# A change to a kernel

A Trainium2 kernel in Tile for eight cores. Each change is traced through the code before it is run; then its result is given, and at the end why.

## The reference

~~~python
import numpy as np
import jax
import jax.numpy as jnp
def _softmax(x, axis=-1):
    return jax.nn.softmax(x, axis=axis)
def _gelu(x):
    return jax.nn.gelu(x, approximate=True)
def _silu(x):
    return jax.nn.silu(x)
def _sigmoid(x):
    return jax.nn.sigmoid(x)
def _layernorm(x, axis=-1, eps=1e-05):
    m = jnp.mean(x, axis=axis, keepdims=True)
    v = jnp.var(x, axis=axis, keepdims=True)
    return (x - m) / jnp.sqrt(v + eps)
def _scatter_add(tgt, idx, src, axis=0):
    return tgt.at[idx].add(src)
def _segment_sum(src, seg, n):
    return jax.ops.segment_sum(src, seg, n)
kernel_name = 'mk_xattn_seq_d1_seqx_r8_172d52'
def setup_float32(seed: int=0):
    np.random.seed(seed)
    _w = jnp.asarray
    def _rec_inputs():
        import jax
        import jax.numpy as jnp
        _rk = jax.random.key(0)
        x = 7.22e-05 + 1 * jax.random.normal(jax.random.fold_in(_rk, 1), (8, 100, 128), jnp.float32)
        _lenS = 100 - jax.random.randint(jax.random.fold_in(_rk, 7), (8,), 0, max(1, 100 // 4) + 1, jnp.int32)
        _lenS2 = 1444 - jax.random.randint(jax.random.fold_in(_rk, 8), (8,), 0, max(1, 1444 // 4) + 1, jnp.int32)
        _ctx_1024P = jax.random.normal(jax.random.fold_in(_rk, 11), (8, 16, 128), jnp.float32)
        _ctx_1024c = jax.random.dirichlet(jax.random.fold_in(_rk, 511), 0.3 * jnp.ones((16,), jnp.float32), (8, 1444))
        _ctx_1024t = jnp.einsum('bsk,bkd->bsd', _ctx_1024c, _ctx_1024P)
        _ctx_1024t = _ctx_1024t * jax.lax.rsqrt(jnp.mean(jnp.square(_ctx_1024t)) + 1e-12) * 0.953939
        ctx_1024 = 4.13588e-05 + 0.999923 * (_ctx_1024t + 0.3 * jax.random.normal(jax.random.fold_in(_rk, 611), (8, 1444, 128), jnp.float32))
        return (x, ctx_1024)
    x, ctx_1024 = _rec_inputs()
    def _L0_xattn_setup():
        import jax, jax.numpy as jnp
        import numpy as np
        N_HEAD, M_DIM, K_DIM, V_DIM = (16, 128, 64, 64)
        LN_EPS = 1e-05
        key = jax.random.key(0)
        ks = jax.random.split(key, 10)
        B, L = (4, 256)
        q = jax.random.normal(ks[0], (B, L, M_DIM), dtype=jnp.float32)
        k = jax.random.normal(ks[1], (B, L, M_DIM), dtype=jnp.float32)
        v = jax.random.normal(ks[2], (B, L, M_DIM), dtype=jnp.float32)
        s = 1.0 / np.sqrt(M_DIM)
        W_qs = jax.random.normal(ks[3], (M_DIM, N_HEAD * K_DIM), dtype=jnp.float32) * s
        W_ks = jax.random.normal(ks[4], (M_DIM, N_HEAD * K_DIM), dtype=jnp.float32) * s
        W_vs = jax.random.normal(ks[5], (M_DIM, N_HEAD * V_DIM), dtype=jnp.float32) * s
        fc_w = jax.random.normal(ks[6], (N_HEAD * V_DIM, M_DIM), dtype=jnp.float32) * (1.0 / np.sqrt(N_HEAD * V_DIM))
        fc_b = jnp.zeros((M_DIM,), dtype=jnp.float32)
        ln_g = jnp.ones((M_DIM,), dtype=jnp.float32)
        ln_b = jnp.zeros((M_DIM,), dtype=jnp.float32)
        return {'q': q, 'k': k, 'v': v, 'W_qs': W_qs, 'W_ks': W_ks, 'W_vs': W_vs, 'fc_w': fc_w, 'fc_b': fc_b, 'ln_g': ln_g, 'ln_b': ln_b}
    _L0_xattn_all = _L0_xattn_setup()
    _L0_xattn_in = {k: v for k, v in _L0_xattn_all.items() if k in ('W_qs', 'W_ks', 'W_vs', 'fc_w', 'fc_b', 'ln_g', 'ln_b')}
    del _L0_xattn_all
    return {'x': x, 'ctx_1024': ctx_1024, 'L0_xattn_W_qs': _L0_xattn_in['W_qs'], 'L0_xattn_W_ks': _L0_xattn_in['W_ks'], 'L0_xattn_W_vs': _L0_xattn_in['W_vs'], 'L0_xattn_fc_w': _L0_xattn_in['fc_w'], 'L0_xattn_fc_b': _L0_xattn_in['fc_b'], 'L0_xattn_ln_g': _L0_xattn_in['ln_g'], 'L0_xattn_ln_b': _L0_xattn_in['ln_b']}
def reference_float32(x, ctx_1024, L0_xattn_W_qs, L0_xattn_W_ks, L0_xattn_W_vs, L0_xattn_fc_w, L0_xattn_fc_b, L0_xattn_ln_g, L0_xattn_ln_b):
    import jax
    import jax.numpy as jnp
    def _L0_xattn_ref(q, k, v, W_qs, W_ks, W_vs, fc_w, fc_b, ln_g, ln_b):
        import jax, jax.numpy as jnp
        import numpy as np
        N_HEAD, M_DIM, K_DIM, V_DIM = (16, 128, 64, 64)
        LN_EPS = 1e-05
        B, Lq, _ = q.shape
        residual = q
        qh = (q @ W_qs).reshape(B, Lq, N_HEAD, K_DIM)
        kh = (k @ W_ks).reshape(B, k.shape[1], N_HEAD, K_DIM)
        vh = (v @ W_vs).reshape(B, v.shape[1], N_HEAD, V_DIM)
        temperature = np.power(K_DIM, 0.5).astype(np.float32)
        attn = jnp.einsum('bqhd,bkhd->bhqk', qh, kh) / temperature
        attn = jax.nn.softmax(attn, axis=-1)
        out = jnp.einsum('bhqk,bkhd->bqhd', attn, vh).reshape(B, Lq, N_HEAD * V_DIM)
        out = out @ fc_w + fc_b
        x = out + residual
        mu = jnp.mean(x, axis=-1, keepdims=True)
        var = jnp.mean(jnp.square(x - mu), axis=-1, keepdims=True)
        return (x - mu) * jax.lax.rsqrt(var + LN_EPS) * ln_g + ln_b
    x = _L0_xattn_ref(x, ctx_1024, ctx_1024, L0_xattn_W_qs, L0_xattn_W_ks, L0_xattn_W_vs, L0_xattn_fc_w, L0_xattn_fc_b, L0_xattn_ln_g, L0_xattn_ln_b)
    return x
_drawn_inputs = setup_float32
def setup_float32(seed=0):
    import zlib
    import numpy as np
    out = dict(_drawn_inputs(seed))
    spreads = {'L0_xattn_fc_b': (0.0, 0.1), 'L0_xattn_ln_g': (1.0, 0.2), 'L0_xattn_ln_b': (0.0, 0.1)}
    factors = {}
    for name, (base, spread) in spreads.items():
        noise = np.random.default_rng([zlib.crc32(name.encode()), seed]).standard_normal(out[name].shape)
        drawn = base * np.exp(spread * noise) if base else spread * noise
        out[name] = jnp.asarray(drawn.astype(out[name].dtype))
    for name, factor in factors.items():
        out[name] = (out[name] * factor).astype(out[name].dtype)
    return out
def setup_inputs():
    return {k: jnp.asarray(v).astype(jnp.bfloat16) for k, v in setup_float32(0).items()}
def reference(**inputs):
    out = reference_float32(**{k: v.astype(jnp.float32) for k, v in inputs.items()})
    return jax.tree.map(lambda v: v.astype(jnp.bfloat16), out)
~~~

## The kernel

This version passes the check below.

~~~python
import concourse.bass as bass
import concourse.tile as tile
from concourse import mybir
from concourse.masks import make_identity
BF = mybir.dt.bfloat16
F32 = mybir.dt.float32
AF = mybir.ActivationFunctionType
ALU = mybir.AluOpType
PSUM = bass.MemoryType.PSUM
ET = mybir.EngineType
NQ, LK, D, H = 100, 1444, 128, 16
NB, REM = 11, 36
MAIN = NB * 128
LIM = 60.0
def input_shard_spec():
    b = ("core_a", "core_b", "hbm")
    return {"x": (b, None, None), "ctx_1024": (b, None, None)}
def kernel(tc, ins, outs):
    nc = tc.nc
    out = outs[0]
    x, ctx = ins["x"], ins["ctx_1024"]
    wq, wk, wv, fc = (ins["L0_xattn_" + n] for n in ("W_qs", "W_ks", "W_vs", "fc_w"))
    fcb, lng, lnb = (ins["L0_xattn_" + n] for n in ("fc_b", "ln_g", "ln_b"))
    PE, ACT, DVE, POOL = nc.tensor, nc.scalar, nc.vector, nc.gpsimd
    with (
        tc.tile_pool(name="sb", bufs=1) as sb,
        tc.tile_pool(name="pp", bufs=4) as pp,
        tc.tile_pool(name="wk", bufs=2) as wkp,
        tc.tile_pool(name="lnp", bufs=4) as lnp,
        tc.tile_pool(name="fbp", bufs=2) as fbp,
        tc.tile_pool(name="psS", bufs=4, space=PSUM) as psS,
        tc.tile_pool(name="psO", bufs=2, space=PSUM) as psO,
        tc.tile_pool(name="psM", bufs=2, space=PSUM) as psM,
    ):
        x_sb = sb.tile([NQ, D], BF, name="x_sb")
        wk_sb = sb.tile([128, 256], BF, name="wk_sb")
        wkT1 = sb.tile([128, 6, 128], BF, name="wkT1")
        ctxT0 = sb.tile([128, 4, 128], BF, name="ctxT0")
        ctxT1 = sb.tile([128, 1, 896], BF, name="ctxT1")
        ctxT2 = sb.tile([128, 2, 128], BF, name="ctxT2")
        wq_sb = [sb.tile([128, n], BF, name=f"wq_sb{n}") for n in (256, 768)]
        wv_sb = sb.tile([128, 1024], BF, name="wv_sb")
        fc_sb = sb.tile([128, 8, D], BF, name="fc_sb")
        c_sb = [sb.tile([128, n, D], BF, name=f"c_sb{n}") for n in (4, NB - 4)]
        ca_sb = sb.tile([128, D], BF, name="ca_sb")
        cb_sb = sb.tile([128, D], BF, name="cb_sb")
        fcb_sb = sb.tile([128, D], BF, name="fcb_sb")
        wvz = sb.tile([128, 8, 2, 128], BF, name="wvz")
        half = [sb.tile([128, 128], BF, name=f"half{i}") for i in range(2)]
        g_sb = sb.tile([NQ, D], BF, name="g_sb")
        b_sb = sb.tile([NQ, D], BF, name="b_sb")
        ident = sb.tile([128, 128], BF, name="ident")
        center = sb.tile([128, D], BF, name="center")
        fc_c = sb.tile([128, 8, D], BF, name="fc_c")
        fcb_c = sb.tile([128, D], BF, name="fcb_c")
        fsum = sb.tile([128, 9], F32, name="fsum")
        fmean = sb.tile([128, 8, 1], F32, name="fmean")
        ones = sb.tile([128, 128], BF, name="ones")
        warm = sb.tile([128, 512], BF, name="warm")
        eps = sb.tile([NQ, 1], F32, name="eps")
        bd0 = [sb.tile([128, 2, NQ], BF, name=f"bd0{pr}") for pr in range(2)]
        bd = [None] + [sb.tile([128, 2, 2, NQ], BF, name=f"bd{q}") for q in range(1, 4)]
        keys = (slice(0, 512), slice(512, MAIN))
        ctx_g = [ctx[0, r, :].rearrange("(p j) d -> p j d", p=128) for r in keys]
        nc.sync.dma_start(out=x_sb[:], in_=x[0, :, :])
        nc.sync.dma_start(out=wq_sb[0][:], in_=wq[:, 0:256])
        nc.sync.dma_start(out=c_sb[0][:], in_=ctx_g[0])
        nc.sync.dma_start_transpose(out=ctxT1[:], in_=ctx[0, keys[1], :])
        nc.sync.dma_start(out=c_sb[1][:], in_=ctx_g[1])
        nc.sync.dma_start_transpose(out=wkT1[:], in_=wk[:, 256:1024])
        with tc.manual_schedule(engines={ET.Pool, ET.DVE}):
            POOL.dma_start(out=wk_sb[:], in_=wk[:, 0:256])
            make_identity(nc, ident[:])
            DVE.memset(warm[:], 0.0)
            DVE.memset(ca_sb[:], 0.0)
            DVE.memset(cb_sb[:], 0.0)
            for pr in range(2):
                DVE.memset(bd0[pr][:], 0.0)
            DVE.memset(fcb_sb[:], 0.0)
            DVE.memset(eps[:], 1e-5)
            DVE.memset(ones[:], 1.0)
            for i in range(2):
                DVE.memset(half[i][:], 0.0)
                DVE.memset(half[i][:, 64 * i:64 * i + 64], 1.0)
            for q in range(1, 4):
                DVE.memset(bd[q][:], 0.0)
            ACT.preload_act_table_set("natural_log_exp_and_others")
            POOL.dma_start(out=ca_sb[0:REM, :], in_=ctx[0, MAIN:LK, :])
            POOL.dma_start(out=cb_sb[64:64 + REM, :], in_=ctx[0, MAIN:LK, :])
            POOL.dma_start(out=wq_sb[1][:], in_=wq[:, 256:1024])
            POOL.dma_start(out=wv_sb[:], in_=wv[:, :])
            POOL.dma_start(out=fc_sb[:], in_=fc.rearrange("(p k) d -> k p d", k=128))
            POOL.dma_start(out=fcb_sb[0:1, :], in_=fcb.rearrange("(o d) -> o d", o=1))
            POOL.dma_start(out=g_sb[:], in_=lng[:].partition_broadcast(NQ))
            POOL.dma_start(out=b_sb[:], in_=lnb[:].partition_broadcast(NQ))
        xT = sb.tile([128, NQ], BF, name="xT")
        wkT0 = [sb.tile([128, 128], BF, name=f"wkT0{pr}") for pr in range(2)]
        qTall = sb.tile([128, 4, 400], BF, name="qTall")
        qT = [qTall[:, q, :] for q in range(4)]
        vo = [sb.tile([128, 2, NQ], BF, name=f"vo{q}") for q in range(4)]
        def blk(j):
            return c_sb[0][:, j, :] if j < 4 else c_sb[1][:, j - 4, :] if j < NB else (ca_sb, cb_sb)[j - NB][:]
        ctxT1_by_block = ctxT1[:].rearrange("d o (p j) -> d (o j) p", j=NB - 4)
        def blkT(j):
            return ctxT0[:, j, :] if j < 4 else ctxT1_by_block[:, j - 4, :] if j < NB else ctxT2[:, j - NB, :]
        def wcol(w, q, pr):
            c0 = (2 * q + pr) * 128 - (256 if q else 0)
            return w[min(q, 1)][:, c0:c0 + 128]
        def tr_ctx(t_out, js, copy, pool, tag):
            t = pool.tile([128, len(js), 128], BF, name="ct_ps", tag=tag)
            for m, j in enumerate(js):
                PE.transpose(t[:, m, :], blk(j), ident[:])
            copy(t_out, t[:])
        def proj_q(q, copies, pool, tag):
            u = pool.tile([128, 2, NQ], F32, name="qh_ps", tag=tag)
            for pr in range(2):
                PE.matmul(u[:, pr, :], lhsT=wcol(wq_sb, q, pr), rhs=xT[:], start=True, stop=True)
            for i in range(2):
                r = slice(64 * i, 64 * i + 64)
                copies[i](bd[q][r, :, i, :], u[r, :, :])
        def proj_k(q, copy, pool, tag):
            e = pool.tile([128, 2, 200], F32, name="qp_ps", tag=tag)
            for pr in range(2):
                PE.matmul(e[:, pr, :], lhsT=wkT1[:, 2 * (q - 1) + pr, :], rhs=bd[q][:, pr, :, :], start=True, stop=True)
            copy(qT[q], e[:].rearrange("p a b -> p (a b)"))
        blocks = [(q, j) for q in range(4) for j in range(NB + 1 - q % 2)]
        N = len(blocks)
        st, P = {}, {}
        def scores(g):
            if g >= N:
                return
            q, j = blocks[g]
            if g == 0:
                st[0] = []
                for pr in range(2):
                    s = (psS, psM)[pr].tile([128, 200], F32, name="s0_ps", tag="sm"[pr])
                    st[0].append(s)
                    PE.matmul(s[:], lhsT=blkT(0), rhs=qT[0][:, 200 * pr:200 * pr + 200], start=True, stop=True)
                return
            s = st[g] = psS.tile([128, 512], F32, name="s_ps", tag="s")
            PE.matmul(s[:, 0:400], lhsT=blkT(j), rhs=qT[q], start=True, stop=j < NB)
            if j == NB:
                PE.matmul(s[:, 0:400], lhsT=blkT(NB + 1), rhs=qT[q + 1], start=False, stop=True)
        def expo(g):
            q, j = blocks[g]
            p, k = (q, j // 2), j % 2
            if k == 0:
                if j == NB - 1 and q % 2 == 0:
                    P[p] = rem[q] = rem[q + 1] = sb.tile([128, 2, 400], BF, name=f"Prem{q}")
                else:
                    P[p] = pp.tile([128, 2, 400], BF, name="P", tag="P", bufs=10)
            if g == 0:
                for pr in range(2):
                    ACT.activation(P[p][:, k, 200 * pr:200 * pr + 200], st[0][pr][:], AF.Exp, scale=0.125)
                return
            ACT.activation(P[p][:, k, :], st[g][:, 0:400], AF.Exp, scale=0.125)
        O, rem, acc = {}, {}, {}
        def pv(g):
            q, j = blocks[g]
            if j == 0:
                O[q] = psO.tile([128, 512], F32, name="o_ps", tag="o")
            mm = [(j, P[q, j // 2][:, j % 2, :])]
            if j == 0 and q % 2 == 1:
                mm = [(NB + 1, rem[q][:, 1, :])] + mm
            last = g + 1 == N or blocks[g + 1][0] != q
            for n, (b, p) in enumerate(mm):
                PE.matmul(O[q][:, 0:400], lhsT=blk(b), rhs=p, start=j == 0 and n == 0, stop=last and n == len(mm) - 1)
        def add_rem(q):
            r = slice(0, REM)
            (DVE if q == 0 else POOL).tensor_tensor(acc[q][r, :], acc[q][r, :], rem[q][r, 1, :], op=ALU.add)
        def add_block(j):
            add = lambda o, x, y: DVE.tensor_tensor(o, x, y, op=ALU.add)
            p, r = (lambda i: P[3, i // 2][:, i % 2, :]), slice(64, 64 + REM)
            if j in (2, 3):
                acc[3, j % 2] = wkp.tile([128, 400], BF, name="acct")
                add(acc[3, j % 2][:], p(j - 2), p(j))
                if j == 3:
                    add(acc[3, 0][r, :], acc[3, 0][r, :], rem[3][r, 1, :])
            elif 3 < j < NB - 1:
                add(acc[3, j % 2][:], acc[3, j % 2][:], p(j))
            if j == NB - 2:
                acc[3] = wkp.tile([128, 400], BF, name="accf")
                add(acc[3][:], acc[3, 0][:], acc[3, 1][:])
        def adds(q, k):
            add = lambda o, x, y: DVE.tensor_tensor(o, x, y, op=ALU.add)
            r = slice(64, 64 + REM) if q % 2 else slice(0, REM)
            if k == 1:
                acc[q, "b"] = wkp.tile([128, 2, 400], BF, name="accb")
                pooled = POOL.tensor_tensor(acc[q, "b"][:], P[q, k - 1][:], P[q, k][:], op=ALU.add)
                if q == 0:
                    tc.hold_ready_signals([list(range(8))], pooled.ins)
            if k == 3:
                a = acc[q, "a"] = wkp.tile([128, 2, 400], BF, name="acca")
                add(a[:], P[q, k - 1][:], P[q, k][:])
                add(a[:], a[:], acc[q, "b"][:])
            if k == 4:
                a = acc[q, "a"]
                f = acc[q] = wkp.tile([128, 400], BF, name="accf")
                add(a[:], a[:], P[q, k][:])
                add(f[:], a[:, 0, :], a[:, 1, :])
                if q % 2 == 1:
                    add(f[r, :], f[r, :], rem[q][r, 1, :])
            if k == 5:
                add(acc[q][:], acc[q][:], P[q, k][:, 0, :])
                if q % 2 == 0: add_rem(q)
        ob = {}
        def evac(q, copies):
            ob[q] = wkp.tile([128, 400], BF, name="ob")
            n = 400 // len(copies)
            for i, cp in enumerate(copies):
                cp(ob[q][:, i * n:(i + 1) * n], O[q][:, i * n:(i + 1) * n])
        fin = {}
        def denominators(q, terms):
            parts = halves(q)
            ls = [pool.tile([128, 2 // len(parts), NQ], F32, name="l_ps", tag=tag)
                  for pool, tag in (((psM, "m"),) if q < 3 else ((psS, "s"), (psO, "o")))]
            fin[q, "l"] = list(zip(ls, parts))
            for t, f in enumerate(terms):
                f = f.rearrange("p (a i n) -> p a i n", a=2, i=2)
                for l, p in fin[q, "l"]:
                    for i in range(2):
                        PE.matmul(l[:], lhsT=half[i][:], rhs=f[:, p, i, :], start=t + i == 0, stop=t == len(terms) - 1 and i == 1)
        def project_v(q, part=None):
            if not part:
                fin[q, "v"] = [(psM if q < 3 else psS).tile([128, 2 // len(halves(q)), NQ], F32, name="v_ps", tag="m" if q < 3 else "s")
                               for _ in halves(q)]
            for pr in range(2) if part is None else (part,):
                v, at = (fin[q, "v"][0], pr) if q < 3 else (fin[q, "v"][pr], 0)
                for i in range(2):
                    c = 2 * pr + i
                    PE.matmul(v[:, at, :], lhsT=wvz[:, 2 * q + pr, i, :], rhs=ob[q][:, c * NQ:(c + 1) * NQ], start=i == 0, stop=i == 1)
        okb = sb.tile([128, 3], BF, name="okb")
        okc = sb.tile([1, 1], mybir.dt.int32, name="okc")
        def halves(q):
            return [slice(0, 2)] if q < 3 else [slice(pr, pr + 1) for pr in range(2)]
        def log_of(q):
            ln = fin[q, "ln"] = lnp.tile([128, 2, NQ], F32, name="ln")
            for l, p in fin[q, "l"]:
                ACT.activation(ln[:, p, :], l[:], AF.Ln)
        def invert(q):
            ln = fin[q, "ln"]
            ri = fin[q, "ri"] = wkp.tile([128, 2, NQ], F32, name="ri")
            for p in halves(q):
                ACT.activation(ri[:, p, :], ln[:, p, :], AF.Exp, scale=-1.0)
            m = fin[q, "sq"] = lnp.tile([128, 2, NQ], F32, name="lnm")
            if q < 3:
                POOL.tensor_tensor(m[:], ln[:], ln[:], op=ALU.mult)
            else:
                ACT.activation(m[:], ln[:], AF.Square)
            if q == 2:
                zero = warm[:, 0:2 * NQ].rearrange("p (a b) -> p a b", a=2)
                POOL.tensor_tensor(m[:], zero, m[:], op=ALU.subtract)
        def count(q):
            sq = lambda i: fin[i, "sq"][:].rearrange("p a b -> p (a b)")
            inside = wkp.tile([128, 2 * NQ], BF, name="inside")
            if q < 2:
                DVE.tensor_scalar(inside[:], sq(q), LIM * LIM, 0.0, op0=ALU.is_le, op1=ALU.add, accum_out=okb[:, q:q + 1])
            else:
                seen = wkp.tile([128, 1], F32, name="seen")
                DVE.tensor_copy(seen[:], sq(2)[:, 0:1])
                DVE.scalar_tensor_tensor(inside[:], sq(3), -(LIM * LIM), sq(2), op0=ALU.add, op1=ALU.is_le, accum_out=okb[:, 2:3])
        def normalize(q):
            ri = fin[q, "ri"]
            for v, p in zip(fin[q, "v"], halves(q)):
                DVE.tensor_tensor(vo[q][:, p, :], v[:], ri[:, p, :], op=ALU.mult)
        V, A = DVE.tensor_copy, ACT.copy
        with tc.manual_schedule(engines={ET.PE, ET.Activation, ET.DVE}):
            wps = psO.tile([128, 512], F32, name="w_ps", tag="o")
            def fill(n, cols=64):
                for _ in range(n):
                    PE.matmul(wps[:, 0:cols], lhsT=warm[:, 0:128], rhs=warm[:, 0:cols], start=True, stop=True)
            fill(3, 512)
            fill(6)
            t = psS.tile([128, NQ], BF, name="xT_ps", tag="s")
            PE.transpose(t[:], x_sb[:], ident[0:NQ, 0:NQ])
            V(xT[:], t[:])
            fill(8)
            half_of = list(enumerate((V, A)))
            us, ts = [], []
            for pr, cp in half_of:
                u = (psS, psM)[pr].tile([128, NQ], F32, name="u_ps", tag="sm"[pr])
                PE.matmul(u[:], lhsT=wcol(wq_sb, 0, pr), rhs=xT[:], start=True, stop=True)
                us.append(u)
                t = (psM, psO)[pr].tile([128, 128], BF, name="wkT0_ps", tag="mo"[pr])
                PE.transpose(t[:], wk_sb[:, 128 * pr:128 * pr + 128], ident[:])
                ts.append(t)
            low, high = slice(0, 64), slice(64, 128)
            V(bd0[0][low, 0, :], us[0][low, :])
            V(bd0[0][high, 1, :], us[0][high, :])
            A(wkT0[0][:], ts[0][:])
            A(bd0[1][low, 0, :], us[1][low, :])
            A(bd0[1][high, 1, :], us[1][high, :])
            V(wkT0[1][:], ts[1][:])
            fill(3)
            tr_ctx(ctxT0[:, 0:1, :], [0], V, psS, "s")
            fill(2)
            for pr, cp in half_of:
                e = (psS, psM)[pr].tile([128, 200], F32, name="e_ps", tag="sm"[pr])
                PE.matmul(e[:], lhsT=wkT0[pr][:], rhs=bd0[pr][:], start=True, stop=True)
                cp(qTall[:, 0, 200 * pr:200 * pr + 200], e[:])
            tr_ctx(ctxT0[:, 1:2, :], [1], A, psM, "m")
            tr_ctx(ctxT0[:, 2:4, :], [2, 3], V, psS, "s")
            for i in range(2):
                DVE.memset(wvz[:, :, i, 64 * (1 - i):64 * (1 - i) + 64], 0.0)
            wvp = wv_sb[:].rearrange("p (a i c) -> p a i c", a=8, i=2)
            fill(2, 70)
            scores(0)
            scores(1)
            tr_ctx(ctxT2[:], [NB, NB + 1], V, psM, "m")
            scores(2)
            def ypairs(p0, p1):
                for p in range(p0, p1):
                    PE.matmul(y[:, 0:D], lhsT=vo[p // 2][:, p % 2, :], rhs=fc_c[:, p, :], start=False, stop=p == 7)
            X = mybir.AxisListType.X
            rows = (slice(0, 4), slice(4, 8))
            def row_means(h):
                r = rows[h]
                DVE.tensor_reduce(fsum[:, r], fc_sb[:, r, :], axis=X, op=ALU.add)
                if h == 0:
                    DVE.tensor_scalar(center[:], ident[:], -1.0 / D, None, op0=ALU.add)
                else:
                    DVE.tensor_reduce(fsum[:, 8:9], fcb_sb[:], axis=X, op=ALU.add)
                    DVE.tensor_scalar(fsum[:, 8:9], fsum[:, 8:9], -1.0 / D, None, op0=ALU.mult)
                DVE.tensor_scalar(fmean[:, r, :], fsum[:, r].unsqueeze(2), 1.0 / D, None, op0=ALU.mult)
            def center_rows(h):
                r = rows[h]
                POOL.tensor_tensor(fc_c[:, r, :], fc_sb[:, r, :], fmean[:, r, :].to_broadcast([128, 4, D]), op=ALU.subtract)
                if h == 1:
                    POOL.tensor_tensor(fcb_c[:], fcb_sb[:], fsum[:, 8:9].to_broadcast([128, D]), op=ALU.add)
            for g in range(N):
                q, j = blocks[g]
                last = g + 1 == N or blocks[g + 1][0] != q
                k = j // 2
                expo(g)
                scores(g + 3)
                if g == N - 2: denominators(2, [acc[2][:]])
                pv(g)
                if g == 4: proj_k(1, V, psM, "m")
                if q in (1, 2) and j == 8: log_of(q - 1)
                if q == 3:
                    add_block(j)
                    continue
                if j % 2 == 0 and not last:
                    continue
                if last and q < 3: evac(q, (V,))
                adds(q, k)
                if q == 0:
                    if k < 3: proj_q(k + 1, (V, V), psM, "m")
                    if k in (3, 4): proj_k(k - 1, V, psM, "m")
                    if k == 5:
                        for i in range(2):
                            V(wvz[:, :, i, 64 * i:64 * i + 64], wvp[:, :, i, :])
                if q == 1:
                    if k == 2:
                        denominators(0, [acc[0][:]])
                        project_v(0)
                    if k == 4:
                        invert(0)
                        count(0)
                        normalize(0)
                if (q, k) in ((1, 1), (2, 1)):
                    row_means(q - 1)
                    center_rows(q - 1)
                if q == 2:
                    if k == 2:
                        denominators(1, [acc[1][:]])
                        project_v(1)
                    if k == 4:
                        invert(1)
                        count(1)
                        normalize(1)
            y = psS.tile([NQ, D + 1], F32, name="y_ps", tag="s")
            DVE.memset(y[:, D:D + 1], (D * 1e-5) ** 0.5)
            evac(3, (V, V))
            log_of(2)
            invert(2)
            denominators(3, [P[3, 5][:, 0, :], acc[3][:]])
            log_of(3)
            invert(3)
            project_v(2)
            seen = wkp.tile([128, 1], F32, name="seen")
            DVE.tensor_copy(seen[:], fin[2, "ri"][:, 0, 0:1])
            normalize(2)
            project_v(3, 0)
            PE.matmul(y[:, 0:D], lhsT=xT[:], rhs=center[:], start=True, stop=False)
            PE.matmul(y[:, 0:D], lhsT=ones[:, 0:NQ], rhs=fcb_c[:], start=False, stop=False)
            project_v(3, 1)
            ypairs(0, 6)
            normalize(3)
            ypairs(6, 8)
            count(3)
            okp = psM.tile([1, 3], F32, name="ok_ps", tag="m")
            PE.matmul(okp[:], lhsT=ones[:, 0:1], rhs=okb[:], start=True, stop=True)
            DVE.tensor_reduce(okc[:], okp[:], axis=mybir.AxisListType.X, op=ALU.min)
            sq = sb.tile([NQ, D + 1], F32, name="sq")
            rs = sb.tile([NQ, 2], F32, name="rs")
            ACT.activation(sq[:], y[:], AF.Square, accum_out=rs[:, 0:1])
            ACT.activation(rs[:, 1:2], rs[:, 0:1], AF.Ln, scale=1.0 / D)
            ACT.activation(rs[:, 1:2], rs[:, 1:2], AF.Exp, scale=-0.5)
            yt = sb.tile([NQ, D], F32, name="yt")
            DVE.tensor_tensor(yt[:], y[:, 0:D], g_sb[:], op=ALU.mult)
            mine = sb.tile([NQ, D], BF, name="mine")
            DVE.scalar_tensor_tensor(mine[:], yt[:], rs[:, 1:2], b_sb[:], op0=ALU.mult, op1=ALU.add)
        def shifted_by_max():
            X = mybir.AxisListType.X
            vof = sb.tile([128, 8, NQ], BF, name="vof")
            spans = [t.rearrange("d a b -> d (a b)") for t in (ctxT0[:], ctxT1[:, :, 0:512], ctxT1[:, :, 512:896], ctxT2[:, 0:1, 0:REM])]
            with tc.For_i(0, 4) as q:
                qs = qTall[:, bass.ds(q, 1), :].rearrange("p a b -> p (a b)")
                top = psM.tile([1, 400], F32, name="top_ps", tag="m")
                for c in range(4):
                    mx = fbp.tile([NQ, 5], F32, name="mx")
                    for m, t in enumerate(spans):
                        n = t.shape[1]
                        s = psS.tile([NQ, 512], F32, name="sf_ps", tag="s")
                        PE.matmul(s[:, 0:n], lhsT=qs[:, c * NQ:(c + 1) * NQ], rhs=t, start=True, stop=True)
                        DVE.tensor_reduce(mx[:, m:m + 1], s[:, 0:n], axis=X, op=ALU.max)
                    DVE.tensor_reduce(mx[:, 4:5], mx[:, 0:4], axis=X, op=ALU.max)
                    nm = fbp.tile([NQ, 1], BF, name="nm")
                    DVE.tensor_scalar(nm[:], mx[:, 4:5], -1.0, None, op0=ALU.mult)
                    PE.matmul(top[:, c * NQ:(c + 1) * NQ], lhsT=nm[:], rhs=ident[0:NQ, 0:NQ], start=True, stop=True)
                row = fbp.tile([1, 400], BF, name="row")
                DVE.tensor_copy(row[:], top[:])
                of = psO.tile([128, 512], F32, name="of_ps", tag="o")
                f = fbp.tile([128, 400], BF, name="ff")
                for j in range(NB + 1):
                    n = 128 if j < NB else REM
                    s = psS.tile([128, 512], F32, name="sf_ps", tag="s")
                    PE.matmul(s[0:n, 0:400], lhsT=blkT(j)[:, 0:n], rhs=qs, start=True, stop=False)
                    PE.matmul(s[0:n, 0:400], lhsT=ones[0:1, 0:n], rhs=row[:], start=False, stop=True)
                    p = fbp.tile([128, 400], BF, name="pf")
                    ACT.activation(p[0:n, :], s[0:n, 0:400], AF.Exp, scale=0.125)
                    PE.matmul(of[:, 0:400], lhsT=blk(j)[0:n, :], rhs=p[0:n, :], start=j == 0, stop=j == NB)
                    if j == 0:
                        DVE.tensor_copy(f[:], p[:])
                    else:
                        DVE.tensor_tensor(f[0:n, :], f[0:n, :], p[0:n, :], op=ALU.add)
                obf = fbp.tile([128, 400], BF, name="obf")
                DVE.tensor_copy(obf[:], of[:, 0:400])
                l = psM.tile([128, 2, NQ], F32, name="lf_ps", tag="m")
                for i in range(2):
                    PE.matmul(l[:], lhsT=half[i][:], rhs=f[:].rearrange("p (a i n) -> p a i n", a=2, i=2)[:, :, i, :], start=i == 0, stop=i == 1)
                ri = fbp.tile([128, 2, NQ], F32, name="rif")
                ACT.activation(ri[:], l[:], AF.Ln)
                ACT.activation(ri[:], ri[:], AF.Exp, scale=-1.0)
                v = psM.tile([128, 2, NQ], F32, name="vf_ps", tag="m")
                for pr in range(2):
                    for i in range(2):
                        c = 2 * pr + i
                        PE.matmul(v[:, pr, :], lhsT=wvz[:, bass.ds(2 * q + pr, 1), i, :].rearrange("p a b -> p (a b)"), rhs=obf[:, c * NQ:(c + 1) * NQ], start=i == 0, stop=i == 1)
                DVE.tensor_tensor(vof[:, bass.ds(2 * q, 2), :], v[:], ri[:], op=ALU.mult)
            yf = psS.tile([NQ, D], F32, name="yf_ps", tag="s")
            PE.matmul(yf[:], lhsT=xT[:], rhs=center[:], start=True, stop=False)
            PE.matmul(yf[:], lhsT=ones[:, 0:NQ], rhs=fcb_c[:], start=False, stop=False)
            for p in range(8):
                PE.matmul(yf[:], lhsT=vof[:, p, :], rhs=fc_c[:, p, :], start=False, stop=p == 7)
            bsf = sb.tile([NQ, 6], F32, name="bsf")
            mvf = sb.tile([NQ, 2], F32, name="mvf")
            rsf = sb.tile([NQ, 1], F32, name="rsf")
            ytf = sb.tile([NQ, D], F32, name="ytf")
            DVE.bn_stats(bsf[:], yf[:])
            DVE.bn_aggr(mvf[:], bsf[:])
            ACT.activation(rsf[:], mvf[:, 1:2], AF.Ln, bias=eps[:])
            ACT.activation(rsf[:], rsf[:], AF.Exp, scale=-0.5)
            DVE.scalar_tensor_tensor(ytf[:], yf[:], mvf[:, 0:1], g_sb[:], op0=ALU.subtract, op1=ALU.mult)
            DVE.tensor_scalar(ytf[:], ytf[:], rsf[:], None, op0=ALU.mult)
            POOL.tensor_tensor(mine[:], ytf[:], b_sb[:], op=ALU.add)
        flag = nc.values_load(okc[:], engines=(ET.PE, ET.Activation, ET.DVE, ET.Pool, ET.SP))
        with tc.If(flag < 128 * 2 * NQ):
            shifted_by_max()
        every = [sb.tile([NQ // 4, 8, 2 * D], BF, name=f"every{h}") for h in range(2)]
        with tc.collective(replica_groups=[list(range(8))], shared_outs=[e[:] for e in every], sems=2) as cc:
            for h in range(2):
                r = slice(50 * h, 50 * h + 50)
                cc.remote_dma_broadcast_einops(every[h][:], mine[r, :], remote_sem=cc.sems[h], repeat="R (p k) f -> S p R (k f)", sizes=dict(k=2))
            for h in range(2):
                arrived = cc.wait_inc(cc.sems[h], 16, acquire=[every[h][:]])
                store = nc.sync.dma_start(out=out[:, 50 * h:50 * h + 50, :].rearrange("r (p k) d -> p r (k d)", k=2), in_=every[h][:])
                tc.declare_no_dep(arrived.ins, cc.triggers[h].ins, reason="arrivals include the own slot")
                tc.declare_no_dep(store.ins, cc.triggers[h].ins, reason="arrivals include the own slot")
~~~

## The check

Each version is built for the chip and then run in the instruction-level simulator with its race detector on. The run must end, and the outputs must be finite and agree with the reference within bounds. A version can fail by a data race, a semaphore race, a deadlock, NaN or inf, wrong values, a read of memory that it has not written, or a refusal by the build. The simulator fills memory that was never written with NaN and refuses most reads of bytes that still belong to an earlier tile. Tile gives a tile its slot at its first write; tiles of one tag take their slots in the order in which the code first writes them, while other ready work may be reordered; a deadlock over slots is found when the kernel is built. The race detector takes semaphore waits and drains, with what follows from them, as order. Queue order serves between TensorE's matmuls and transposes, except in the row-tile case below; on another engine it does not order a compute instruction's write after an earlier compute instruction's read, whatever the distance. It also counts as data races, when nothing orders them, two engines on one PSUM bank and 32-partition quadrant, reads included; two matmuls from different row tiles of one tiling mode into one bank and quadrant; and two Pool instructions in which different Q7 cores both read or both write the same 16 partitions, the cores being counted from each operand's start partition. A wait on an engine's compute instruction covers its earlier compute instructions. Most reads of SBUF or PSUM bytes last written under another tensor's name are refused, padding included.

## Change 1, to the kernel above

~~~diff
--- before.py
+++ after.py
@@ -57,6 +57,7 @@
         fmean = sb.tile([128, 8, 1], F32, name="fmean")
         ones = sb.tile([128, 128], BF, name="ones")
         warm = sb.tile([128, 512], BF, name="warm")
+        minus_half = sb.tile([NQ, 1], F32, name="minus_half")
         eps = sb.tile([NQ, 1], F32, name="eps")
         bd0 = [sb.tile([128, 2, NQ], BF, name=f"bd0{pr}") for pr in range(2)]
         bd = [None] + [sb.tile([128, 2, 2, NQ], BF, name=f"bd{q}") for q in range(1, 4)]
@@ -78,6 +79,7 @@
                 DVE.memset(bd0[pr][:], 0.0)
             DVE.memset(fcb_sb[:], 0.0)
             DVE.memset(eps[:], 1e-5)
+            DVE.memset(minus_half[:], -0.5)
             DVE.memset(ones[:], 1.0)
             for i in range(2):
                 DVE.memset(half[i][:], 0.0)
@@ -395,8 +397,7 @@
             sq = sb.tile([NQ, D + 1], F32, name="sq")
             rs = sb.tile([NQ, 2], F32, name="rs")
             ACT.activation(sq[:], y[:], AF.Square, accum_out=rs[:, 0:1])
-            ACT.activation(rs[:, 1:2], rs[:, 0:1], AF.Ln, scale=1.0 / D)
-            ACT.activation(rs[:, 1:2], rs[:, 1:2], AF.Exp, scale=-0.5)
+            POOL.tensor_tensor(rs[:, 1:2], rs[:, 0:1], minus_half[:], op=ALU.pow)
             yt = sb.tile([NQ, D], F32, name="yt")
             DVE.tensor_tensor(yt[:], y[:, 0:D], g_sb[:], op=ALU.mult)
             mine = sb.tile([NQ, D], BF, name="mine")
~~~

### Trace

1. The diff by hunk.
   - Hunk 1 adds `minus_half = sb.tile([NQ, 1], F32, ...)` in the pool `sb` (bufs=1), one small SBUF column with a tag of its own.
   - Hunk 2 adds `DVE.memset(minus_half[:], -0.5)` between the memsets of `eps` and `ones`, inside the first manual schedule.
   - Hunk 3 removes two ACT instructions, the `Ln` with `scale=1.0 / D` and the `Exp` with `scale=-0.5`. It adds one Pool instruction, `POOL.tensor_tensor(rs[:, 1:2], rs[:, 0:1], minus_half[:], op=ALU.pow)`.
   - No PSUM tile, semaphore or loop index changes.

2. Is `minus_half` written under its own name before it is read? The memset covers `[:]`, 100 partitions by 1 fp32, and the Pool read takes exactly those elements. The memset is traced at the head of the kernel and the read near its end, and Tile orders Pool after DVE through the tile's access history. The value is exactly -0.5 in fp32. The memset line closes this.

3. Space: the new tile has 4 bytes of data per partition, so even with padding it is small beside SBUF. No sum is needed.

4. Is the operand placement legal for Pool? `rs` and `minus_half` are both `sb` tiles, so all three operands lie in SBUF. PSUM, which the Trainium skill's PSUM page says GpSimd cannot touch, is not involved: `y` is still read by ACT and DVE only. Shapes agree at [100, 1], all fp32, all starting at partition 0. The Trainium skill does not say whether `pow` is offered for a two-tensor Pool instruction; no printed line settles that, so a refusal remains a small possibility.

5. Is anything unordered around `rs`? ACT writes `rs[:, 0:1]` through `accum_out`, Pool reads that column and writes `rs[:, 1:2]`, and DVE reads `rs[:, 1:2]` as the scalar of `scalar_tensor_tensor`.
   - These are cross-engine read-after-write pairs on one tile, for which Tile generates the waits.
   - The removed ACT instructions carried only the ACT-to-ACT and ACT-to-DVE dependencies of the same two columns; Pool's now stand in their place.
   - Pool is absent from the second `manual_schedule` engine set, so its place among the Pool work is Tile's to choose. Its inputs still hold it until the `Square` is done.
   - On the Q7 side, all operands start at partition 0, so each core stays on its own 16 partitions.

6. What number does `rs[:, 1:2]` have to be?
   - `center` is `ident * 1 - 1/D`, from `DVE.tensor_scalar(center[:], ident[:], -1.0 / D, None, op0=ALU.add)`. Thus `xT` times `center` gives the residual less its mean.
   - `fc_c` and `fcb_c` subtract their row means likewise, with `fmean = fsum / D` and `fsum[:, 8:9]` multiplied by `-1.0 / D`.
   - Therefore `y[:, 0:D]` holds the deviation from the mean at full scale, with no factor of D taken out.

7. The extra column is `(D * 1e-5) ** 0.5`, whose square is 128e-5. `ACT.activation(sq[:], y[:], AF.Square, accum_out=rs[:, 0:1])` therefore sums to D·var + D·eps = 128·(var + eps). The earlier pair computed exp(-0.5·ln(that / 128)) = (var + eps)^-0.5, which is the reference's `rsqrt(var + LN_EPS)`.

8. The new instruction computes (128·(var + eps))^-0.5. The factor is 128^-0.5 = 0.0884, so the scale comes out 11.3 times too small. With var = 1, the old value is about 1.0 and the new about 0.088.

9. Is the factor restored elsewhere? `yt` is `y[:, 0:D] * g_sb`, and `g_sb` is `lng` broadcast unchanged by DMA. `mine` is `yt * rs[:, 1:2] + b_sb`, with `b_sb` the unchanged `lnb`. Nothing multiplies by sqrt(128), and the collective only copies `mine` to the stores.

10. Could the fallback hide it? `shifted_by_max` rewrites `mine` with its own `rsf`, but only when `flag < 128 * 2 * NQ`, that is, when a count falls short. These inputs are made for the main path, and that branch stays a guard. On the main path `mine` keeps the small scale. The sum of squares is positive because of the eps column, so `pow` yields a finite number.

11. Weighing: storage, initialisation, ordering and operand placement close. The certain fault is the lost `scale=1.0 / D`: the normalised part of every output is shrunk by 11.3, far beyond bf16 rounding. The forecast is finite but wrong outputs, with a build refusal of `pow` on Pool as the lesser risk.

Verdict before the run: it gives wrong values (chance of passing: 3 in 100).

### Result

The version gave wrong values.

~~~text
AssertionError: relative error 9.080625e-01 > 2e-2
assert 0.9080624770269654 < 0.02
~~~

## Trying a fix

Step 8 found this fault. Its 0.0884 leaves the normalised part off by 1 - 0.0884 = 0.912; the unscaled `b_sb` dilutes that to the message's 0.90806, against 0.02. The `Square` line must supply the lost 1/D through its own scale, so that `pow` stays on Pool.

~~~diff
--- before.py
+++ after.py
@@ -397,5 +397,5 @@
             sq = sb.tile([NQ, D + 1], F32, name="sq")
             rs = sb.tile([NQ, 2], F32, name="rs")
-            ACT.activation(sq[:], y[:], AF.Square, accum_out=rs[:, 0:1])
+            ACT.activation(sq[:], y[:], AF.Square, scale=D ** -0.5, accum_out=rs[:, 0:1])
             POOL.tensor_tensor(rs[:, 1:2], rs[:, 0:1], minus_half[:], op=ALU.pow)
             yt = sb.tile([NQ, D], F32, name="yt")
~~~

ACTIVATE applies its scale before the function, so each square is y²/128. The 128 deviations and the eps column then sum to var + 1e-5, and `pow` with -0.5 gives the reference's factor. No tile, wait or instruction is added. The failing run already built and finished with `pow` on Pool, and `sq` has no other reader. The one small risk left is a second numerical fault hidden behind the first. Chance of passing: 96 in 100.

The patched version passed the check.

The pass confirms that the scale inside the `Square` restores the factor. It bears out step 7's sum and leaves `pow` on Pool, so the patch cures the fault, adds no order and gives up no part of the change. `D ** -0.5` is rounded in fp32, where 1/128 is exact, which is far below the bound. The run does not show each element to be exact, and the patched version was not run on a chip.

## Why change 1 failed

The rule is that a layer norm's inverse root needs the mean of the squared deviations (plus eps), not their sum. Before the change `scale=1.0 / D` on the `Ln` made the sum in `rs[:, 0:1]` a mean, and that operand protected these lines. A two-tensor `pow` with `minus_half` has no scale to carry it.

This is arithmetic in the code, so a chip evaluating the same expression would return the same wrong scale (not run).

The trace in hindsight. The forecast was right, and by the true cause. Step 8 decided it, with step 9 showing that `g_sb` and `b_sb` do not restore the factor. Steps 8 and 9 hold.

The results settle step 4's doubt for the build and simulator only: the failing version was built and ran with `pow` on Pool, and the patched version passed with it. They agree with step 10 too: had the fallback rewritten `mine`, its own `rsf` would have given the right scale. Step 10's statement that these inputs stay on the main path rested on the design of the guard, not on a count.

To carry over. When an activation pair is replaced by one power instruction, carry over every `scale=` that the pair applied; here check whether the accumulator holds a sum or a mean before taking its inverse root.
